# A change to a kernel

A Trainium2 kernel in Tile. Each change is traced through the code before it is run; then its result is given, and at the end why.

## The inputs

From the reference program:

~~~python
kernel_name = 'mk_adj_preln_d2_adj_512_c6f238'
~~~

The reference program's inputs, by name, type and shape:

~~~text
x: float32 [64, 256, 512]
adj: bool [64, 256, 256]
L0_gnn_map_w: float32 [512, 512]
L0_gnn_map_b: float32 [512]
L0_gnn_q_w: float32 [512, 512]
L0_gnn_q_b: float32 [512]
L0_gnn_k_w: float32 [512, 512]
L0_gnn_k_b: float32 [512]
L0_gnn_gcn_map_w: float32 [512, 512]
L0_gnn_gcn_map_b: float32 [512]
L0_gnn_gcn_W: float32 [64, 64]
L1_gnn_Wq: float32 [512, 256]
L1_gnn_Wk: float32 [512, 256]
L1_gnn_Wv: float32 [512, 256]
L1_gnn_Wo: float32 [256, 512]
L1_gnn_bo: float32 [512]
~~~

## The kernel

This version passes the check below.

~~~python
from contextlib import ExitStack
import concourse.bass as bass
import concourse.tile as tile
from concourse import mybir
from concourse.masks import make_identity
from concourse._compat import with_exitstack
F32 = mybir.dt.float32
BF16 = mybir.dt.bfloat16
I32 = mybir.dt.int32
U8 = mybir.dt.uint8
AF = mybir.ActivationFunctionType
ALU = mybir.AluOpType
AX = mybir.AxisListType
BIG = 2.0 ** 100
LN_EPS = 1e-5
COS_EPS = 1e-8
THRESHOLD = 0.1
SUM_MAX = 2.0 ** 60
class Weights:
    def __init__(self, nc, const, a):
        P, D, DH = 128, a["x"].shape[2], 64
        self.nc, self.const, self.a = nc, const, a
        self.ident = const.tile([P, P], F32, name="ident")
        make_identity(nc, self.ident)
        self.wm, self.bm = self.load_w("map_wT", "wm"), self.load_b("map_b", "bm")
        self.gt = const.tile([P, P], F32, name="gt")
        nc.vector.memset(self.gt, 0.0)
        for j in range(2):
            nc.scalar.dma_start(out=self.gt[j * DH:(j + 1) * DH, j * DH:(j + 1) * DH], in_=a["gcn_WT"])
        self.gb = const.tile([P, D // P], F32, name="gb")
        nc.scalar.dma_start(out=self.gb, in_=a["gcn_map_b"].rearrange("(c p) -> p c", p=P))
        self.ident_b = const.tile([P, P], BF16, name="ident_b")
        nc.vector.tensor_copy(self.ident_b, self.ident)
        self.ones = const.tile([P, DH], F32, name="ones")
        nc.vector.memset(self.ones, 1.0)
        self.blk32 = const.tile([P, 32], F32, name="blk32")
        nc.vector.memset(self.blk32, 0.0)
        self.sel = const.tile([P, 2, P], F32, name="sel")
        for j in range(2):
            nc.vector.memset(self.blk32[j * DH:(j + 1) * DH, j * 16:(j + 1) * 16], 1.0)
            for k in range(2):
                r = 32 * k + 16 * j
                nc.vector.tensor_add(self.sel[:, k, j * DH:(j + 1) * DH], self.ident[:, r:r + 1].to_broadcast([P, DH]),
                                     self.ident[:, r + DH:r + DH + 1].to_broadcast([P, DH]))
        self.wc = const.tile([P, D // P, D], F32, name="wc")
        self.bc = const.tile([P, D], F32, name="bc")
    def load_w(self, key, name):
        ap = self.a[key]
        t = self.const.tile([128, ap.shape[0] // 128, ap.shape[1]], F32, name=name)
        self.nc.gpsimd.dma_start(out=t, in_=ap.rearrange("(c p) f -> p c f", p=128))
        return t
    def load_seven(self, key, name):
        ap = self.a[key]
        half = ap.shape[0] // 2
        t = self.const.tile([128, 7, half // 128, half], F32, name=name)
        for n, (i, j) in enumerate(((0, 0), (1, 0), (1, 1), (0, 1))):
            block = ap[i * half:(i + 1) * half, j * half:(j + 1) * half]
            self.nc.gpsimd.dma_start(out=t[:, n], in_=block.rearrange("(c p) f -> p c f", p=128))
        return t
    def finish_seven(self, t):
        sub = self.nc.vector.tensor_sub
        sub(t[:, 5], t[:, 2], t[:, 3])
        sub(t[:, 3], t[:, 3], t[:, 0])
        sub(t[:, 4], t[:, 2], t[:, 3])
        sub(t[:, 6], t[:, 1], t[:, 4])
    def load_b(self, key, name):
        ap = self.a[key]
        t = self.const.tile([128, ap.shape[0] // 128], F32, name=name)
        self.nc.scalar.dma_start(out=t, in_=ap.rearrange("(c p) -> p c", p=128))
        return t
    def load_rest(self):
        self.wq, self.bq = self.load_seven("q_wT", "wq"), self.load_b("q_b", "bq")
        self.wk, self.bk = self.load_seven("k_wT", "wk"), self.load_b("k_b", "bk")
        self.wv1 = self.load_w("Wv", "wv1")
        self.wq1, self.wk1 = self.load_w("Wq", "wq1"), self.load_w("Wk", "wk1")
        self.wo1 = self.load_w("Wo", "wo1")
        bo = self.a["bo"]
        self.bo_b = self.const.tile([128, bo.shape[0]], F32, name="bo_b")
        self.nc.gpsimd.dma_start(out=self.bo_b, in_=bass.AP(tensor=bo.tensor, offset=bo.offset,
                                                            ap=[[0, 128], [1, bo.shape[0]]]))
    def load_folded(self, gws):
        gw = self.a["gcn_map_w"].rearrange("(c p) f -> p c f", p=128)
        for k, t in enumerate(gws):
            self.nc.gpsimd.dma_start(out=t, in_=gw[:, 2 * k:2 * k + 2, :])
    def fold(self, gws, gbb, bank):
        nc, P = self.nc, 128
        NKC = self.wc.shape[1]
        nc.vector.tensor_copy(gbb, self.gb[:, :, None].to_broadcast([P, NKC, P]))
        p = bank("p_bc", [P, NKC * P])
        for k in range(NKC):
            nc.tensor.matmul(p[:, k * P:(k + 1) * P], gbb[:, k, :], self.gt, start=True, stop=True)
        nc.vector.tensor_copy(self.bc, p)
        for c in range(NKC):
            p = bank(f"p_wc{c}", [P, NKC * P])
            for k in range(NKC):
                nc.tensor.matmul(p[:, k * P:(k + 1) * P], gws[k // 2][:, k % 2, c * P:(c + 1) * P], self.gt,
                                 start=True, stop=True)
            nc.vector.tensor_copy(self.wc[:, c, :], p)
@with_exitstack
def fast_path(ctx, tc, a, w, chk, out):
    nc = tc.nc
    x, adj = a["x"], a["adj"]
    B, S, D = x.shape
    P, DH = 128, 64
    H0, NKC = D // DH, D // P
    INNER = a["Wq"].shape[1]
    NIC = INNER // P
    NT = S // P
    SCALE = DH ** -0.5
    io = ctx.enter_context(tc.tile_pool(name="io", bufs=4))
    sb2 = ctx.enter_context(tc.tile_pool(name="sb2", bufs=2))
    sb1 = ctx.enter_context(tc.tile_pool(name="sb1", bufs=1))
    small = ctx.enter_context(tc.tile_pool(name="small", bufs=4))
    ring = ctx.enter_context(tc.tile_pool(name="ring", bufs=8, space=bass.MemoryType.PSUM))
    x_t = x.rearrange("b (t p) d -> b p t d", p=P)
    adj_t = adj.rearrange("b (t p) c -> b p t c", p=P)
    out_t = out.rearrange("b (t p) d -> b p t d", p=P)
    def bank(name, shape=(P, 2, S), dtype=F32):
        return ring.tile(list(shape), dtype, tag="bank", name=name)
    class Graph:
        pass
    def load(i):
        g = Graph()
        g.i, g.last, g.q, g.d = i, i == B - 1, {}, {}
        g.xs = io.tile([P, NT, D], F32, tag="xs", name=f"xs{i}")
        nc.sync.dma_start(out=g.xs, in_=x_t[i])
        g.ad = io.tile([P, NT, S], U8, tag="ad", name=f"ad{i}", bufs=3)
        nc.sync.dma_start(out=g.ad, in_=adj_t[i])
        return g
    def moments(g, tag):
        st = small.tile([P, NT, 6], F32, tag="st", name=f"st{tag}")
        g.mv = small.tile([P, NT, 2], F32, tag="mv", name=f"mv{tag}")
        for t in range(NT):
            nc.vector.bn_stats(st[:, t, :], g.xs[:, t, :])
            nc.vector.bn_aggr(g.mv[:, t, :], st[:, t, :])
        g.rs = small.tile([P, NT], F32, tag="rs", name=f"rs{tag}")
        nc.vector.tensor_scalar_add(g.rs, g.mv[:, :, 1], LN_EPS)
    def deviations(g):
        nc.scalar.activation(g.rs, g.rs, AF.Sqrt)
        nc.vector.reciprocal(g.rs, g.rs)
    def normalized(g, tag):
        g.xn = []
        for t in range(NT):
            xn = sb2.tile([P, D], F32, tag="xn", name=f"xn{tag}_{t}")
            nc.vector.tensor_scalar(xn, g.xs[:, t, :], g.mv[:, t, 0:1], g.rs[:, t:t + 1],
                                    op0=ALU.subtract, op1=ALU.mult)
            g.xn.append(xn)
    def turned(g, tag):
        hT = sb1.tile([P, NKC, S], F32, tag="hT", name=f"hT{tag}")
        for t, xn in enumerate(g.xn):
            p = bank(f"p_t{tag}_{t}", [P, NKC, P])
            for c in range(NKC):
                nc.tensor.transpose(p[:, c, :], xn[:, c * P:(c + 1) * P], w.ident)
            nc.scalar.activation(hT[:, :, t * P:(t + 1) * P], p, AF.Relu)
        return hT
    def features_first(wt, src, ms, name):
        p = bank(name)
        nk = wt.shape[1]
        for n, m in enumerate(ms):
            for c in range(nk):
                nc.tensor.matmul(p[:, n, :], wt[:, c, m * P:(m + 1) * P], src[:, c, :],
                                 start=(c == 0), stop=(c == nk - 1))
        return p
    HC = NKC // 2
    def left_factors(src, name):
        a = [src[:, HC * k:HC * (k + 1), t * P:(t + 1) * P] for t in range(2) for k in range(2)]
        ss = sb1.tile([P, 4, HC, P], F32, tag="wide", name=f"ss{name}")
        nc.gpsimd.tensor_add(ss[:, 0], a[2], a[3])
        nc.gpsimd.tensor_sub(ss[:, 1], ss[:, 0], a[0])
        nc.gpsimd.tensor_sub(ss[:, 2], a[0], a[2])
        nc.gpsimd.tensor_sub(ss[:, 3], a[1], ss[:, 1])
        return a + [ss[:, k] for k in range(4)]
    def seven_products(left, wt, bias, dst, name):
        a11, a12, a21, a22, s1, s2, s3, s4 = left
        pa = bank(f"{name}_a", [P, 2, HC, P])
        pb = bank(f"{name}_b", [P, 2, HC, P])
        pc = bank(f"{name}_c", [P, HC, P])
        opened = set()
        def product(p, region, block, src):
            for f in range(HC):
                for c in range(HC):
                    nc.tensor.matmul(region[:, f, :], wt[:, block, c, f * P:(f + 1) * P], src[:, c, :],
                                     start=p not in opened, stop=True, skip_group_check=True)
                    opened.add(p)
        def biased(region, features, what, bufs=2):
            t = sb1.tile([P, HC, P], F32, tag=f"u{what}", name=f"u{what}{name}", bufs=bufs)
            for f in range(HC):
                m = HC * features + f
                nc.scalar.activation(t[:, f, :], region[:, f, :], AF.Identity, bias=bias[:, m:m + 1])
            return t
        def out(tokens, features, x, y):
            nc.vector.tensor_add(dst[:, HC * features:HC * (features + 1), tokens * P:(tokens + 1) * P], x, y)
        product("a", pa[:, 0], 1, a12)
        p2 = biased(pa[:, 0], 0, 2, bufs=1)
        product("a", pa[:, 1], 0, a11)
        out(0, 0, pa[:, 1], p2)
        yield
        product("c", pc, 6, a22)
        p4 = biased(pc, 0, 4)
        yield
        product("b", pb[:, 0], 3, s1)
        p5 = biased(pb[:, 0], 1, 5)
        product("b", pb[:, 1], 2, s4)
        yield
        product("a", pa[:, 1], 4, s2)
        u4 = sb1.tile([P, HC, P], F32, tag="uu", name=f"uu{name}")
        nc.vector.tensor_add(u4, pa[:, 1], p5)
        out(0, 1, pb[:, 1], u4)
        yield
        product("a", pa[:, 1], 5, s3)
        out(1, 1, pa[:, 1], p5)
        out(1, 0, pa[:, 1], p4)
    def edges(g):
        g.adb = sb1.tile([P, NT, S], BF16, tag="adb", name=f"adb{g.i}")
        nc.gpsimd.tensor_copy(g.adb, g.ad)
        g.keep = small.tile([P, NT], F32, tag="keep", name=f"keep{g.i}")
        nc.gpsimd.tensor_scalar(g.keep, g.ad[:, :, 0], -1.0, 1.0, op0=ALU.mult, op1=ALU.add)
    def masks(g):
        pa = bank(f"p_a{g.i}", [P, NT, S], BF16)
        for j in range(NT):
            for t in range(NT):
                nc.tensor.transpose(pa[:, j, t * P:(t + 1) * P], g.adb[:, t, j * P:(j + 1) * P], w.ident_b)
        g.mask0 = sb2.tile([P, NT * S], BF16, tag="mask0", name=f"mask0_{g.i}")
        g.mask1 = sb2.tile([P, NT * S], BF16, tag="mask1", name=f"mask1_{g.i}", bufs=3)
        paf = pa.rearrange("p j q -> p (j q)")
        nc.scalar.copy(g.mask1, paf)
        nc.scalar.activation(g.mask0, paf, AF.Copy, scale=-1.0, bias=1.0)
    def mapped(g):
        g.mT = sb1.tile([P, NKC, S], F32, tag="mT", name=f"mT{g.i}")
        g.sq = []
        for n in range(NKC // 2):
            p = features_first(w.wm, g.hT, (2 * n, 2 * n + 1), f"p_m{g.i}_{n}")
            for m in (2 * n, 2 * n + 1):
                nc.vector.tensor_scalar_add(g.mT[:, m, :], p[:, m - 2 * n, :], w.bm[:, m:m + 1])
            sq = sb2.tile([P, 2, S], F32, tag="sq", name=f"sq{g.i}_{n}")
            nc.scalar.activation(sq, g.mT[:, 2 * n:2 * n + 2, :], AF.Square)
            g.sq.append(sq)
        g.left = left_factors(g.mT, f"q{g.i}")
    def messages(g, t):
        if t == 0:
            g.sem = sb1.tile([P, NT, D], F32, tag="sem", name=f"sem{g.i}")
        p = bank(f"p_s{g.i}_{t}", [P, D])
        for c in range(NKC):
            nc.tensor.matmul(p, g.hT[:, c, t * P:(t + 1) * P], w.wc[:, c, :], start=(c == 0), stop=(c == NKC - 1))
        nc.vector.tensor_add(g.sem[:, t, :], p, w.bc)
    def norms(g):
        p = bank(f"p_n{g.i}", [P, S])
        for c in range(NKC):
            nc.tensor.matmul(p[32 * c:32 * (c + 1), :], w.blk32, g.sq[c // 2][:, c % 2, :], start=True, stop=True)
        return p
    def lengths(g, p):
        g.rn = sb1.tile([P, S], F32, tag="rn", name=f"rn{g.i}")
        nc.vector.tensor_scalar_max(g.rn, p, COS_EPS * COS_EPS)
    def spread(g):
        ps = [bank(f"p_b{g.i}_{h}") for h in range(2)]
        for k in range(2):
            for h in range(2):
                r = slice(h * DH, (h + 1) * DH)
                nc.tensor.matmul(ps[h][:, k, :], w.sel[r, k, :], g.rn[r, :], start=True, stop=True)
        g.nT = sb1.tile([P, NKC, S], F32, tag="nT", name=f"nT{g.i}")
        for h in range(2):
            c = slice(2 * h, 2 * h + 2)
            nc.vector.tensor_mul(g.nT[:, c, :], g.mT[:, c, :], ps[h])
    def queries_and_keys(g):
        g.qT = sb1.tile([P, NKC, S], F32, tag="qT", name=f"qT{g.i}")
        g.kT = sb1.tile([P, NKC, S], F32, tag="kT", name=f"kT{g.i}")
        q = seven_products(g.left, w.wq, w.bq, g.qT, f"p_q{g.i}")
        k = seven_products(g.left, w.wk, w.bk, g.kT, f"p_k{g.i}")
        for step in (q, k, q, q, k, q, k, k, q, k):
            next(step, None)
    def products(rows, cols, c, name):
        ps = [bank(f"{name}_{s}", [P, NT, S]) for s in range(2)]
        for j in range(NT):
            for s in range(2):
                h = slice(s * DH, (s + 1) * DH)
                nc.tensor.matmul(ps[s][:, j, :], rows[h, c, j * P:(j + 1) * P], cols[h, c, :], start=True, stop=True)
        return ps
    def exps(ps, mask, name):
        e = sb2.tile([P, 2, NT * S], F32, tag="e", name=f"e{name}", bufs=6)
        for s, p in enumerate(ps):
            nc.scalar.activation(e[:, s, :], p.rearrange("p j q -> p (j q)"), AF.Exp, scale=SCALE)
        nc.vector.tensor_mul(e, e, mask[:, None, :].to_broadcast([P, 2, NT * S]))
        return e
    def far(ps, e, name):
        q = sb2.tile([P, 2, NT * S], F32, tag="a", name=f"a{name}", bufs=4)
        for s, p in enumerate(ps):
            nc.vector.scalar_tensor_tensor(q[:, s, :], p.rearrange("p j q -> p (j q)"), THRESHOLD, e[:, s, :],
                                           op0=ALU.is_gt, op1=ALU.mult)
        return q
    def halves(e, name):
        d = sb2.tile([P, 2, S], F32, tag="d", name=f"d{name}", bufs=6)
        nc.gpsimd.tensor_add(d, e[:, :, :S], e[:, :, S:])
        return d
    def weighed(av, n, vs, q, h0):
        for j in range(NT):
            for s in range(2):
                nc.tensor.matmul(av[s * DH:(s + 1) * DH, n, :], vs[:, j, (h0 + s) * DH:(h0 + s + 1) * DH],
                                 q[:, s, j * S:(j + 1) * S], start=(j == 0), stop=(j == NT - 1))
    def far_off(g, c, co):
        g.q[c] = far(co, g.e[c], f"{g.i}_{c}")
        if not g.last:
            nc.gpsimd.tensor_add(g.e[c], g.e[c], g.q[c])
            g.d[c] = halves(g.e[c], f"0_{g.i}_{c}")
    def values(g, n):
        av = bank(f"av{g.i}_{n}")
        for c in (2 * n, 2 * n + 1):
            weighed(av, c - 2 * n, g.sem, g.q[c], 2 * c)
        nc.scalar.activation(g.avs[:, 2 * n:2 * n + 2, :], av, AF.Relu)
    def sums(g):
        sm = bank(f"sm{g.i}")
        for n in range(2):
            for k in range(4):
                c, s = 2 * n + k // 2, k % 2
                if g.last:
                    parts = [t[:, s, j * S:(j + 1) * S] for t in (g.e[c], g.q[c]) for j in range(NT)]
                else:
                    parts = [g.d[c][:, s, :]]
                for m, part in enumerate(parts):
                    nc.tensor.matmul(sm[32 * k:32 * (k + 1), n, :], w.ones[:, :32], part,
                                     start=(m == 0), stop=(m == len(parts) - 1))
        nc.scalar.activation(g.sms, sm, AF.Copy, accum_out=chk[:, g.i, 0:1])
    def sums_back(g):
        rt = bank(f"rt{g.i}", [P, NT, 2, P])
        for t in range(NT):
            for n in range(2):
                nc.tensor.transpose(rt[:, t, n, :], g.sms[:, n, t * P:(t + 1) * P], w.ident)
        r = small.tile([P, NT * H0], F32, tag="r", name=f"r{g.i}")
        nc.vector.reciprocal(r, rt.rearrange("p t n (k r) -> p (t n k) r", r=32)[:, :, 0])
        rc = small.tile([P, NT * H0], F32, tag="rc", name=f"rc{g.i}")
        nc.scalar.activation(rc, r, AF.Copy, accum_out=chk[:, g.i, 1:2])
        g.rk = small.tile([P, NT, H0], F32, tag="rk", name=f"rk{g.i}")
        for t in range(NT):
            nc.vector.tensor_scalar_mul(g.rk[:, t, :], r[:, t * H0:(t + 1) * H0], g.keep[:, t:t + 1])
    def heads_back(g):
        for t in range(NT):
            p = bank(f"p_l{g.i}_{t}", [P, NKC, P])
            for c in range(NKC):
                nc.tensor.transpose(p[:, c, :], g.avs[:, c, t * P:(t + 1) * P], w.ident)
            o = sb2.tile([P, H0, DH], F32, tag="o", name=f"o{g.i}_{t}")
            nc.vector.tensor_mul(o, p.rearrange("p c (h d) -> p (c h) d", d=DH),
                                 g.rk[:, t, :, None].to_broadcast([P, H0, DH]))
            nc.gpsimd.tensor_add(g.xs[:, t, :], g.xs[:, t, :], o.rearrange("p h d -> p (h d)"))
    def values1(b):
        av = bank(f"av1_{b.i}")
        for c in range(NIC):
            weighed(av, c, b.v, b.e1[c], 2 * c)
        b.avs1 = sb1.tile([P, NIC, S], F32, tag="avs1", name=f"avs1_{b.i}")
        nc.scalar.copy(b.avs1, av)
    def sums1(b):
        zb = bank(f"zb{b.i}")
        for c in range(NIC):
            for s in range(2):
                parts = [b.e1[c][:, s, j * S:(j + 1) * S] for j in range(NT)] if b.last else [b.d1[c][:, s, :]]
                for m, part in enumerate(parts):
                    nc.tensor.matmul(zb[s * DH:(s + 1) * DH, c, :], w.ones, part,
                                     start=(m == 0), stop=(m == len(parts) - 1))
        b.z = sb1.tile([P, NIC, S], F32, tag="z", name=f"z{b.i}")
        nc.scalar.activation(b.z, zb, AF.Copy, accum_out=chk[:, b.i, 2:3])
    def divided(b):
        rz = b.rz = sb1.tile([P, NIC, S], F32, tag="rz", name=f"rz{b.i}")
        nc.vector.reciprocal(rz, b.z)
        b.oT = sb1.tile([P, NIC, S], F32, tag="oT", name=f"oT{b.i}")
        nc.vector.tensor_mul(b.oT, b.avs1, rz)
    def result(b, t):
        p = bank(f"p_o{b.i}_{t}", [P, D])
        for c in range(NIC):
            nc.tensor.matmul(p, b.oT[:, c, t * P:(t + 1) * P], w.wo1[:, c, :], start=(c == 0), stop=(c == NIC - 1))
        nc.vector.tensor_add(b.xs[:, t, :], p, b.xs[:, t, :])
    def period(i):
        g = graphs.get(i) if i < B else None
        b, nx, n2 = graphs.get(i - 1), graphs.get(i + 1), graphs.get(i + 2)
        if g:
            spread(g)
            g.e = [exps(products(g.kT, g.qT, c, f"sc0_{i}_{c}"), g.mask0, f"0_{i}_{c}") for c in range(NKC)]
        if nx:
            mapped(nx)
        co, sc = {}, {}
        for c in range(NKC):
            if g:
                co[c] = products(g.nT, g.nT, c, f"co{i}_{c}")
            if b and c == 1:
                sc = [products(b.k1T, b.q1T, k, f"sc1_{b.i}_{k}") for k in range(NIC)]
            if g and c < 2:
                far_off(g, c, co[c])
        if b:
            b.e1 = [exps(sc[k], b.mask1, f"1_{b.i}_{k}") for k in range(NIC)]
            if not b.last:
                b.d1 = [halves(b.e1[k], f"1_{b.i}_{k}") for k in range(NIC)]
        if g:
            far_off(g, 2, co[2])
            far_off(g, 3, co[3])
        if nx:
            queries_and_keys(nx)
        if n2:
            edges(n2)
            moments(n2, f"0_{n2.i}")
        if b:
            values1(b)
            sums1(b)
            divided(b)
        if g:
            g.avs = sb1.tile([P, NKC, S], F32, tag="wide", name=f"avs{i}")
            g.sms = sb1.tile([P, 2, S], F32, tag="sms", name=f"sms{i}")
            values(g, 0)
            values(g, 1)
            sums(g)
        if nx:
            p_n = norms(nx)
        if b:
            nc.scalar.activation(b.z, b.rz, AF.Copy, accum_out=chk[:, b.i, 3:4])
        if b:
            result(b, 0)
        if g:
            sums_back(g)
            heads_back(g)
        if nx:
            lengths(nx, p_n)
            messages(nx, 0)
        if g:
            moments(g, f"1_{i}")
            deviations(g)
        if n2:
            deviations(n2)
        if g:
            normalized(g, f"1_{i}")
        if nx:
            nc.scalar.activation(nx.rn, nx.rn, AF.Sqrt)
            nc.vector.reciprocal(nx.rn, nx.rn)
            messages(nx, 1)
        if g:
            hT = turned(g, f"1_{i}")
            for t in range(NT):
                nc.gpsimd.tensor_add(g.xs[:, t, :], g.xs[:, t, :], w.bo_b)
        if n2:
            normalized(n2, f"0_{n2.i}")
        if b:
            result(b, 1)
            nc.sync.dma_start(out=out_t[b.i], in_=b.xs)
        if i + 3 < B:
            graphs[i + 3] = load(i + 3)
        if g:
            g.v = sb1.tile([P, NT, INNER], F32, tag="v", name=f"v{i}")
            p = bank(f"p_v{i}", [P, NT, INNER])
            for t in range(NT):
                for c in range(NKC):
                    nc.tensor.matmul(p[:, t, :], hT[:, c, t * P:(t + 1) * P], w.wv1[:, c, :],
                                     start=(c == 0), stop=(c == NKC - 1))
            nc.scalar.copy(g.v, p)
            g.q1T = sb1.tile([P, NIC, S], F32, tag="q1T", name=f"q1T{i}")
            g.k1T = sb1.tile([P, NIC, S], F32, tag="k1T", name=f"k1T{i}")
            nc.scalar.copy(g.q1T, features_first(w.wq1, hT, range(NIC), f"p_q1{i}"))
            nc.scalar.copy(g.k1T, features_first(w.wk1, hT, range(NIC), f"p_k1{i}"))
        if n2:
            masks(n2)
            n2.hT = turned(n2, f"0_{n2.i}")
    with tc.manual_schedule():
        graphs = {0: load(0)}
        gws = [sb2.tile([P, 2, D], F32, tag="e", name=f"gw{k}", bufs=6) for k in range(2)]
        w.load_folded(gws)
        graphs.update({n: load(n) for n in range(1, min(3, B))})
        w.load_rest()
        def first(n):
            edges(graphs[n])
            moments(graphs[n], f"0_{n}")
            deviations(graphs[n])
            normalized(graphs[n], f"0_{n}")
            masks(graphs[n])
            graphs[n].hT = turned(graphs[n], f"0_{n}")
        first(0)
        g = graphs[0]
        mapped(g)
        w.fold(gws, sb2.tile([P, NKC, P], F32, tag="o", name="gbb"), bank)
        for t in (w.wq, w.wk):
            w.finish_seven(t)
        p_n = norms(g)
        lengths(g, p_n)
        nc.scalar.activation(g.rn, g.rn, AF.Sqrt)
        nc.vector.reciprocal(g.rn, g.rn)
        messages(g, 0)
        messages(g, 1)
        queries_and_keys(g)
        if B > 1:
            first(1)
        for i in range(B + 1):
            period(i)
@with_exitstack
def general_path(ctx, tc, a, w, out):
    nc = tc.nc
    x, adj = a["x"], a["adj"]
    B, S, D = x.shape
    P, DH = 128, 64
    H0, NKC = D // DH, D // P
    INNER = a["Wq"].shape[1]
    H1, NIC = INNER // DH, INNER // P
    NT = S // P
    SCALE = DH ** -0.5
    one = ctx.enter_context(tc.tile_pool(name="gone", bufs=1))
    wq = one.tile([P, NKC, D], F32, tag="gwq", name="gwq")
    nc.sync.dma_start(out=wq, in_=a["q_wT"].rearrange("(c p) f -> p c f", p=P))
    wk = one.tile([P, NKC, D], F32, tag="gwk", name="gwk")
    nc.sync.dma_start(out=wk, in_=a["k_wT"].rearrange("(c p) f -> p c f", p=P))
    two = ctx.enter_context(tc.tile_pool(name="gtwo", bufs=2))
    small = ctx.enter_context(tc.tile_pool(name="gsmall", bufs=4))
    ps2 = ctx.enter_context(tc.tile_pool(name="gps2", bufs=2, space=bass.MemoryType.PSUM))
    ps1 = ctx.enter_context(tc.tile_pool(name="gps1", bufs=4, space=bass.MemoryType.PSUM))
    blk = one.tile([P, P], F32, tag="gblk", name="gblk")
    nc.vector.memset(blk, 0.0)
    for j in range(P // DH):
        nc.vector.memset(blk[j * DH:(j + 1) * DH, j * DH:(j + 1) * DH], 1.0)
    x_t = x.rearrange("b (t p) d -> p (b t) d", p=P)
    adj_t = adj.rearrange("b (t p) c -> p (b t) c", p=P)
    out_t = out.rearrange("b (t p) d -> p (b t) d", p=P)
    def bank(name, shape):
        return ps1.tile(shape, F32, tag="gbank", name=name)
    def norm_relu_T(xs, tag):
        hT = one.tile([P, NKC, S], F32, tag="ghT", name=f"ghT{tag}")
        for t in range(NT):
            st = small.tile([P, 6], F32, tag="gst", name=f"gst{tag}_{t}")
            mv = small.tile([P, 2], F32, tag="gmv", name=f"gmv{tag}_{t}")
            rs = small.tile([P, 1], F32, tag="grs", name=f"grs{tag}_{t}")
            nc.vector.bn_stats(st, xs[:, t, :])
            nc.vector.bn_aggr(mv, st)
            nc.vector.tensor_scalar_add(rs, mv[:, 1:2], LN_EPS)
            nc.scalar.activation(rs, rs, AF.Sqrt)
            nc.vector.reciprocal(rs, rs)
            xn = two.tile([P, D], F32, tag="gxn", name=f"gxn{tag}_{t}")
            nc.vector.tensor_scalar(xn, xs[:, t, :], mv[:, 0:1], rs, op0=ALU.subtract, op1=ALU.mult)
            p = bank(f"gp_t{tag}_{t}", [P, NKC, P])
            for c in range(NKC):
                nc.tensor.transpose(p[:, c, :], xn[:, c * P:(c + 1) * P], w.ident)
            nc.scalar.activation(hT[:, :, t * P:(t + 1) * P], p, AF.Relu)
        return hT
    def features_first(wt, src, m, name):
        p = bank(name, [P, S])
        nk = wt.shape[1]
        for c in range(nk):
            nc.tensor.matmul(p, wt[:, c, m * P:(m + 1) * P], src[:, c, :], start=(c == 0), stop=(c == nk - 1))
        return p
    def tokens_first(wt, src, t, name):
        nk, width = wt.shape[1], wt.shape[2]
        p = bank(name, [P, width])
        for c in range(nk):
            nc.tensor.matmul(p, src[:, c, t * P:(t + 1) * P], wt[:, c, :], start=(c == 0), stop=(c == nk - 1))
        return p
    def exp_scores(neg, qT, kT, t, c0, name, sums=None):
        sc = ps2.tile([P, 2, 2, S], F32, tag="gsc", name=f"gsc{name}")
        for s in range(2):
            nc.tensor.matmul(sc[:, s], w.ident_b, neg[:, t:t + 1, :].to_broadcast([P, 2, S]),
                             start=True, stop=False)
        for i in range(2):
            for s in range(2):
                nc.tensor.matmul(sc[:, s, i, :], qT[s * DH:(s + 1) * DH, c0 + i, t * P:(t + 1) * P],
                                 kT[s * DH:(s + 1) * DH, c0 + i, :], start=False, stop=(i == 1))
        mx = small.tile([P, 2, 2], F32, tag="gmx", name=f"gmx{name}")
        nc.vector.tensor_reduce(mx, sc, AX.X, ALU.max)
        nc.vector.tensor_scalar_mul(mx, mx, -SCALE)
        e = two.tile([P, 2, 2, S], F32, tag="ge", name=f"ge{name}")
        for s in range(2):
            for i in range(2):
                j = 2 * i + s
                nc.scalar.activation(e[:, s, i, :], sc[:, s, i, :], AF.Exp, bias=mx[:, s, i:i + 1], scale=SCALE,
                                     accum_out=None if sums is None else sums[:, j:j + 1])
        return e
    def mix(e, v, h0, name):
        eT = two.tile([P, 2, 2, NT, P], F32, tag="geT", name=f"geT{name}")
        for s in range(2):
            p = bank(f"gp_eT{name}_{s}", [P, 2, NT, P])
            for i in range(2):
                for k in range(NT):
                    nc.tensor.transpose(p[:, i, k, :], e[:, s, i, k * P:(k + 1) * P], w.ident)
            nc.vector.tensor_copy(eT[:, s], p)
        av = bank(f"gp_av{name}", [P, 4, DH + 1])
        for i in range(2):
            for s in range(2):
                j = 2 * i + s
                for k in range(NT):
                    nc.tensor.matmul(av[:, j, :], eT[:, s, i, k, :], v[:, k, h0 + j, :],
                                     start=(k == 0), stop=(k == NT - 1))
        return av
    with tc.For_i(0, B) as b:
        xs = one.tile([P, NT, D], F32, tag="gxs", name="gxs")
        nc.sync.dma_start(out=xs, in_=x_t[:, bass.ds(b * NT, NT), :])
        ad = one.tile([P, NT, S], U8, tag="gad", name="gad")
        nc.sync.dma_start(out=ad, in_=adj_t[:, bass.ds(b * NT, NT), :])
        neg0 = one.tile([P, NT, S], BF16, tag="gneg0", name="gneg0")
        nc.gpsimd.tensor_scalar(neg0, ad, -BIG, 0.0, op0=ALU.mult, op1=ALU.add)
        neg1 = one.tile([P, NT, S], BF16, tag="gneg1", name="gneg1")
        nc.gpsimd.tensor_scalar(neg1, ad, -1.0, BIG, op0=ALU.add, op1=ALU.mult)
        keep = one.tile([P, NT], F32, tag="gkeep", name="gkeep")
        nc.gpsimd.tensor_scalar(keep, ad[:, :, 0], -1.0, 1.0, op0=ALU.mult, op1=ALU.add)
        hT = norm_relu_T(xs, "0")
        mT = one.tile([P, NKC, S], F32, tag="gmT", name="gmT")
        nT = one.tile([P, NKC, S], F32, tag="gnT", name="gnT")
        for m in range(NKC):
            p = features_first(w.wm, hT, m, f"gp_m{m}")
            nc.vector.tensor_scalar_add(mT[:, m, :], p, w.bm[:, m:m + 1])
        sem = one.tile([P, NT, H0, DH + 1], F32, tag="gsem", name="gsem")
        nc.gpsimd.memset(sem[:, :, :, DH:], 1.0)
        for t in range(NT):
            p = tokens_first(w.wc, hT, t, f"gp_s{t}")
            nc.vector.tensor_add(sem[:, t, :, :DH], p.rearrange("p (h d) -> p h d", d=DH),
                                 w.bc.rearrange("p (h d) -> p h d", d=DH))
        for m in range(NKC):
            sq = two.tile([P, S], F32, tag="gsq", name=f"gsq{m}")
            nc.gpsimd.tensor_mul(sq, mT[:, m, :], mT[:, m, :])
            p = bank(f"gp_n{m}", [P, S])
            nc.tensor.matmul(p, blk, sq, start=True, stop=True)
            rn = two.tile([P, S], F32, tag="grn", name=f"grn{m}")
            nc.vector.tensor_scalar_max(rn, p, COS_EPS * COS_EPS)
            nc.scalar.activation(rn, rn, AF.Sqrt)
            nc.vector.reciprocal(rn, rn)
            nc.gpsimd.tensor_mul(nT[:, m, :], mT[:, m, :], rn)
        qT = one.tile([P, NKC, S], F32, tag="gqT", name="gqT")
        kT = one.tile([P, NKC, S], F32, tag="gkT", name="gkT")
        for m in range(NKC):
            p = features_first(wq, mT, m, f"gp_q{m}")
            nc.scalar.activation(qT[:, m, :], p, AF.Identity, bias=w.bq[:, m:m + 1])
            p = features_first(wk, mT, m, f"gp_k{m}")
            nc.vector.tensor_scalar_add(kT[:, m, :], p, w.bk[:, m:m + 1])
        for t in range(NT):
            for g in range(H0 // 4):
                name = f"0_{t}_{g}"
                zs = small.tile([P, 4], F32, tag="gzs", name=f"gzs{name}")
                e = exp_scores(neg0, qT, kT, t, 2 * g, name, sums=zs)
                co = ps2.tile([P, 2, 2, S], F32, tag="gsc", name=f"gco{name}")
                for c in range(2):
                    for s in range(2):
                        nc.tensor.matmul(co[:, s, c, :],
                                         nT[s * DH:(s + 1) * DH, 2 * g + c, t * P:(t + 1) * P],
                                         nT[s * DH:(s + 1) * DH, 2 * g + c, :], start=True, stop=True)
                nc.vector.scalar_tensor_tensor(e, co, THRESHOLD, e, op0=ALU.is_gt, op1=ALU.mult)
                av = mix(e, sem, 4 * g, name)
                r = small.tile([P, 4], F32, tag="gr", name=f"gr{name}")
                nc.vector.scalar_tensor_tensor(r, av[:, :, DH], keep[:, t:t + 1], zs, op0=ALU.mult, op1=ALU.add)
                nc.vector.reciprocal(r, r)
                nc.vector.tensor_scalar_mul(r, r, keep[:, t:t + 1])
                o = two.tile([P, 4, DH], F32, tag="go", name=f"go{name}")
                nc.vector.scalar_tensor_tensor(o, av[:, :, :DH], 0.0, r[:, :, None].to_broadcast([P, 4, DH]),
                                               op0=ALU.max, op1=ALU.mult)
                xg = xs[:, t, g * 4 * DH:(g + 1) * 4 * DH]
                nc.gpsimd.tensor_add(xg, xg, o.rearrange("p h d -> p (h d)"))
        hT = norm_relu_T(xs, "1")
        for t in range(NT):
            nc.gpsimd.tensor_add(xs[:, t, :], xs[:, t, :], w.bo_b)
        q1T = one.tile([P, NIC, S], F32, tag="gq1T", name="gq1T")
        k1T = one.tile([P, NIC, S], F32, tag="gk1T", name="gk1T")
        for m in range(NIC):
            nc.scalar.copy(q1T[:, m, :], features_first(w.wq1, hT, m, f"gp_q1{m}"))
            nc.vector.tensor_copy(k1T[:, m, :], features_first(w.wk1, hT, m, f"gp_k1{m}"))
        v = one.tile([P, NT, H1, DH + 1], F32, tag="gv", name="gv")
        nc.gpsimd.memset(v[:, :, :, DH:], 1.0)
        for t in range(NT):
            p = tokens_first(w.wv1, hT, t, f"gp_v{t}")
            nc.scalar.copy(v[:, t, :, :DH], p.rearrange("p (h d) -> p h d", d=DH))
        for t in range(NT):
            name = f"1_{t}"
            e = exp_scores(neg1, q1T, k1T, t, 0, name)
            av = mix(e, v, 0, name)
            r = small.tile([P, 4], F32, tag="gr", name=f"gr{name}")
            nc.vector.reciprocal(r, av[:, :, DH])
            o = two.tile([P, 4, DH], F32, tag="go", name=f"go{name}")
            nc.vector.tensor_mul(o, av[:, :, :DH], r[:, :, None].to_broadcast([P, 4, DH]))
            of = o.rearrange("p h d -> p (h d)")
            p = bank(f"gp_oT{name}", [P, NIC, P])
            for c in range(NIC):
                nc.tensor.transpose(p[:, c, :], of[:, c * P:(c + 1) * P], w.ident)
            oT = two.tile([P, NIC, P], F32, tag="goT", name=f"goT{name}")
            nc.scalar.copy(oT, p)
            p = bank(f"gp_o{name}", [P, D])
            for c in range(NIC):
                nc.tensor.matmul(p, oT[:, c, :], w.wo1[:, c, :], start=(c == 0), stop=(c == NIC - 1))
            y = two.tile([P, D], F32, tag="gy", name=f"gy{name}")
            nc.vector.tensor_add(y, p, xs[:, t, :])
            nc.sync.dma_start(out=out_t[:, bass.ds(b * NT + t, 1), :], in_=y[:, None, :])
@with_exitstack
def two_layer_kernel(
    ctx: ExitStack,
    tc: tile.TileContext,
    x: bass.AP,
    adj: bass.AP,
    map_wT: bass.AP,
    map_b: bass.AP,
    q_wT: bass.AP,
    q_b: bass.AP,
    k_wT: bass.AP,
    k_b: bass.AP,
    gcn_map_w: bass.AP,
    gcn_map_b: bass.AP,
    gcn_WT: bass.AP,
    Wq: bass.AP,
    Wk: bass.AP,
    Wv: bass.AP,
    Wo: bass.AP,
    bo: bass.AP,
    out: bass.AP,
):
    nc = tc.nc
    a = dict(x=x, adj=adj, map_wT=map_wT, map_b=map_b, q_wT=q_wT, q_b=q_b, k_wT=k_wT, k_b=k_b,
             gcn_map_w=gcn_map_w, gcn_map_b=gcn_map_b, gcn_WT=gcn_WT, Wq=Wq, Wk=Wk, Wv=Wv, Wo=Wo, bo=bo)
    P = 128
    const = ctx.enter_context(tc.tile_pool(name="const", bufs=1))
    w = Weights(nc, const, a)
    B = x.shape[0]
    chk = const.tile([P, B, 4], F32, name="chk")
    nc.vector.memset(chk, 0.0)
    fast_path(tc, a, w, chk, out)
    bad = const.tile([1, 1], I32, name="bad")
    with tc.tile_pool(name="fps", bufs=1, space=bass.MemoryType.PSUM) as psum:
        nc.vector.tensor_single_scalar(chk, chk, SUM_MAX, op=ALU.is_le)
        ok = const.tile([P, 1], F32, name="ok")
        nc.vector.tensor_reduce(ok, chk, AX.XY, ALU.min)
        p = psum.tile([1, P], F32, name="p_ok")
        nc.tensor.transpose(p, ok, w.ident)
        low = const.tile([1, 1], F32, name="low")
        nc.vector.tensor_reduce(low, p, AX.X, ALU.min)
        nc.vector.tensor_scalar(bad, low, -1.0, 1.0, op0=ALU.mult, op1=ALU.add)
    with tc.If(nc.values_load(bad[0:1, 0:1]) > 0):
        general_path(tc, a, w, out)
_INS = ["x", "adj", "L0_gnn_map_w", "L0_gnn_map_b", "L0_gnn_q_w", "L0_gnn_q_b", "L0_gnn_k_w", "L0_gnn_k_b",
        "L0_gnn_gcn_map_w", "L0_gnn_gcn_map_b", "L0_gnn_gcn_W", "L1_gnn_Wq", "L1_gnn_Wk", "L1_gnn_Wv",
        "L1_gnn_Wo", "L1_gnn_bo"]
_TRANSPOSED = {"L0_gnn_map_w", "L0_gnn_q_w", "L0_gnn_k_w", "L0_gnn_gcn_W"}
def kernel(**inputs):
    import numpy as _np
    import concourse.bacc as _bacc
    import concourse.tile as _tile
    from concourse import mybir as _mybir
    from concourse.bass_utils import run_bass_kernel_spmd as _run
    nc = _bacc.Bacc("TRN2", target_bir_lowering=False, num_devices=1)
    arrays, args = {}, []
    for name in _INS:
        a = _np.asarray(inputs[name])
        a = _np.ascontiguousarray(a.T if name in _TRANSPOSED else a)
        arrays[f"in_{name}_dram"] = a
        args.append(nc.dram_tensor(f"in_{name}_dram", a.shape, _mybir.dt.from_np(a.dtype), kind="ExternalInput").ap())
    o = nc.dram_tensor("out_0_dram", inputs["x"].shape, _mybir.dt.float32, kind="ExternalOutput").ap()
    with _tile.TileContext(nc) as tc:
        two_layer_kernel(tc, *args, o)
    r = _run(nc, [arrays], core_ids=[0])
    return r.results[0]["out_0_dram"]
~~~

## The check

Each version is built for the chip and then run in the instruction-level simulator with its race detector on. The run must end, and the outputs must be finite and agree with the reference within bounds. A version can fail by a data race, a semaphore race, a deadlock, NaN or inf, wrong values, a read of memory that it has not written, or a refusal by the build. The simulator fills memory that was never written with NaN and refuses most reads of bytes that still belong to an earlier tile. Tile gives a tile its slot at its first write; tiles of one tag take their slots in the order in which the code first writes them, while other ready work may be reordered; a deadlock over slots is found when the kernel is built.

## Change 1, to the kernel above

~~~diff
--- before.py
+++ after.py
@@ -121,7 +121,7 @@
         pass
     def load(i):
         g = Graph()
-        g.i, g.last, g.q, g.d = i, i == B - 1, {}, {}
+        g.i, g.last, g.e, g.d = i, i == B - 1, {}, {}
         g.xs = io.tile([P, NT, D], F32, tag="xs", name=f"xs{i}")
         nc.sync.dma_start(out=g.xs, in_=x_t[i])
         g.ad = io.tile([P, NT, S], U8, tag="ad", name=f"ad{i}", bufs=3)
@@ -146,7 +146,7 @@
                                     op0=ALU.subtract, op1=ALU.mult)
             g.xn.append(xn)
     def turned(g, tag):
-        hT = sb1.tile([P, NKC, S], F32, tag="hT", name=f"hT{tag}")
+        hT = sb2.tile([P, NKC, S], F32, tag="hT", name=f"hT{tag}")
         for t, xn in enumerate(g.xn):
             p = bank(f"p_t{tag}_{t}", [P, NKC, P])
             for c in range(NKC):
@@ -164,7 +164,7 @@
     HC = NKC // 2
     def left_factors(src, name):
         a = [src[:, HC * k:HC * (k + 1), t * P:(t + 1) * P] for t in range(2) for k in range(2)]
-        ss = sb1.tile([P, 4, HC, P], F32, tag="wide", name=f"ss{name}")
+        ss = sb1.tile([P, 4, HC, P], F32, tag="ss", name=f"ss{name}")
         nc.gpsimd.tensor_add(ss[:, 0], a[2], a[3])
         nc.gpsimd.tensor_sub(ss[:, 1], ss[:, 0], a[0])
         nc.gpsimd.tensor_sub(ss[:, 2], a[0], a[2])
@@ -172,9 +172,6 @@
         return a + [ss[:, k] for k in range(4)]
     def seven_products(left, wt, bias, dst, name):
         a11, a12, a21, a22, s1, s2, s3, s4 = left
-        pa = bank(f"{name}_a", [P, 2, HC, P])
-        pb = bank(f"{name}_b", [P, 2, HC, P])
-        pc = bank(f"{name}_c", [P, HC, P])
         opened = set()
         def product(p, region, block, src):
             for f in range(HC):
@@ -182,34 +179,35 @@
                     nc.tensor.matmul(region[:, f, :], wt[:, block, c, f * P:(f + 1) * P], src[:, c, :],
                                      start=p not in opened, stop=True, skip_group_check=True)
                     opened.add(p)
-        def biased(region, features, what, bufs=2):
-            t = sb1.tile([P, HC, P], F32, tag=f"u{what}", name=f"u{what}{name}", bufs=bufs)
+        def biased(region, features, what):
+            t = sb2.tile([P, HC, P], F32, tag=f"u{what}", name=f"u{what}{name}")
             for f in range(HC):
                 m = HC * features + f
                 nc.scalar.activation(t[:, f, :], region[:, f, :], AF.Identity, bias=bias[:, m:m + 1])
             return t
         def out(tokens, features, x, y):
             nc.vector.tensor_add(dst[:, HC * features:HC * (features + 1), tokens * P:(tokens + 1) * P], x, y)
-        product("a", pa[:, 0], 1, a12)
-        p2 = biased(pa[:, 0], 0, 2, bufs=1)
-        product("a", pa[:, 1], 0, a11)
-        out(0, 0, pa[:, 1], p2)
+        p24 = bank(f"{name}_24", [P, 2, HC, P])
+        product("24", p24[:, 0], 1, a12)
+        product("24", p24[:, 1], 6, a22)
+        p2 = biased(p24[:, 0], 0, 2)
+        p4 = biased(p24[:, 1], 0, 4)
         yield
-        product("c", pc, 6, a22)
-        p4 = biased(pc, 0, 4)
+        pz = bank(f"{name}_z", [P, HC, P])
+        product("z", pz, 0, a11)
+        out(0, 0, pz, p2)
+        p53 = bank(f"{name}_53", [P, 2, HC, P])
+        product("53", p53[:, 0], 3, s1)
+        product("53", p53[:, 1], 2, s4)
+        p5 = biased(p53[:, 0], 1, 5)
+        product("z", pz, 4, s2)
+        u4 = sb2.tile([P, HC, P], F32, tag="uu", name=f"uu{name}")
+        nc.vector.tensor_add(u4, pz, p5)
+        out(0, 1, p53[:, 1], u4)
         yield
-        product("b", pb[:, 0], 3, s1)
-        p5 = biased(pb[:, 0], 1, 5)
-        product("b", pb[:, 1], 2, s4)
-        yield
-        product("a", pa[:, 1], 4, s2)
-        u4 = sb1.tile([P, HC, P], F32, tag="uu", name=f"uu{name}")
-        nc.vector.tensor_add(u4, pa[:, 1], p5)
-        out(0, 1, pb[:, 1], u4)
-        yield
-        product("a", pa[:, 1], 5, s3)
-        out(1, 1, pa[:, 1], p5)
-        out(1, 0, pa[:, 1], p4)
+        product("z", pz, 5, s3)
+        out(1, 1, pz, p5)
+        out(1, 0, pz, p4)
     def edges(g):
         g.adb = sb1.tile([P, NT, S], BF16, tag="adb", name=f"adb{g.i}")
         nc.gpsimd.tensor_copy(g.adb, g.ad)
@@ -238,7 +236,7 @@
         g.left = left_factors(g.mT, f"q{g.i}")
     def messages(g, t):
         if t == 0:
-            g.sem = sb1.tile([P, NT, D], F32, tag="sem", name=f"sem{g.i}")
+            g.sem = sb2.tile([P, NT, D], F32, tag="sem", name=f"sem{g.i}")
         p = bank(f"p_s{g.i}_{t}", [P, D])
         for c in range(NKC):
             nc.tensor.matmul(p, g.hT[:, c, t * P:(t + 1) * P], w.wc[:, c, :], start=(c == 0), stop=(c == NKC - 1))
@@ -261,13 +259,12 @@
         for h in range(2):
             c = slice(2 * h, 2 * h + 2)
             nc.vector.tensor_mul(g.nT[:, c, :], g.mT[:, c, :], ps[h])
-    def queries_and_keys(g):
+    def queries(g):
         g.qT = sb1.tile([P, NKC, S], F32, tag="qT", name=f"qT{g.i}")
+        return seven_products(g.left, w.wq, w.bq, g.qT, f"p_q{g.i}")
+    def keys(g):
         g.kT = sb1.tile([P, NKC, S], F32, tag="kT", name=f"kT{g.i}")
-        q = seven_products(g.left, w.wq, w.bq, g.qT, f"p_q{g.i}")
-        k = seven_products(g.left, w.wk, w.bk, g.kT, f"p_k{g.i}")
-        for step in (q, k, q, q, k, q, k, k, q, k):
-            next(step, None)
+        return seven_products(g.left, w.wk, w.bk, g.kT, f"p_k{g.i}")
     def products(rows, cols, c, name):
         ps = [bank(f"{name}_{s}", [P, NT, S]) for s in range(2)]
         for j in range(NT):
@@ -281,12 +278,10 @@
             nc.scalar.activation(e[:, s, :], p.rearrange("p j q -> p (j q)"), AF.Exp, scale=SCALE)
         nc.vector.tensor_mul(e, e, mask[:, None, :].to_broadcast([P, 2, NT * S]))
         return e
-    def far(ps, e, name):
-        q = sb2.tile([P, 2, NT * S], F32, tag="a", name=f"a{name}", bufs=4)
+    def far(ps, e):
         for s, p in enumerate(ps):
-            nc.vector.scalar_tensor_tensor(q[:, s, :], p.rearrange("p j q -> p (j q)"), THRESHOLD, e[:, s, :],
+            nc.vector.scalar_tensor_tensor(e[:, s, :], p.rearrange("p j q -> p (j q)"), THRESHOLD, e[:, s, :],
                                            op0=ALU.is_gt, op1=ALU.mult)
-        return q
     def halves(e, name):
         d = sb2.tile([P, 2, S], F32, tag="d", name=f"d{name}", bufs=6)
         nc.gpsimd.tensor_add(d, e[:, :, :S], e[:, :, S:])
@@ -297,24 +292,23 @@
                 nc.tensor.matmul(av[s * DH:(s + 1) * DH, n, :], vs[:, j, (h0 + s) * DH:(h0 + s + 1) * DH],
                                  q[:, s, j * S:(j + 1) * S], start=(j == 0), stop=(j == NT - 1))
     def far_off(g, c, co):
-        g.q[c] = far(co, g.e[c], f"{g.i}_{c}")
+        far(co, g.e[c])
         if not g.last:
-            nc.gpsimd.tensor_add(g.e[c], g.e[c], g.q[c])
-            g.d[c] = halves(g.e[c], f"0_{g.i}_{c}")
+            for j in range(NT):
+                nc.gpsimd.tensor_add(g.d[c], g.d[c], g.e[c][:, :, j * S:(j + 1) * S])
     def values(g, n):
         av = bank(f"av{g.i}_{n}")
         for c in (2 * n, 2 * n + 1):
-            weighed(av, c - 2 * n, g.sem, g.q[c], 2 * c)
+            weighed(av, c - 2 * n, g.sem, g.e[c], 2 * c)
         nc.scalar.activation(g.avs[:, 2 * n:2 * n + 2, :], av, AF.Relu)
     def sums(g):
         sm = bank(f"sm{g.i}")
         for n in range(2):
             for k in range(4):
                 c, s = 2 * n + k // 2, k % 2
+                parts = [g.d[c][:, s, :]]
                 if g.last:
-                    parts = [t[:, s, j * S:(j + 1) * S] for t in (g.e[c], g.q[c]) for j in range(NT)]
-                else:
-                    parts = [g.d[c][:, s, :]]
+                    parts += [g.e[c][:, s, j * S:(j + 1) * S] for j in range(NT)]
                 for m, part in enumerate(parts):
                     nc.tensor.matmul(sm[32 * k:32 * (k + 1), n, :], w.ones[:, :32], part,
                                      start=(m == 0), stop=(m == len(parts) - 1))
@@ -371,7 +365,9 @@
         b, nx, n2 = graphs.get(i - 1), graphs.get(i + 1), graphs.get(i + 2)
         if g:
             spread(g)
-            g.e = [exps(products(g.kT, g.qT, c, f"sc0_{i}_{c}"), g.mask0, f"0_{i}_{c}") for c in range(NKC)]
+            for c in range(NKC):
+                g.e[c] = exps(products(g.kT, g.qT, c, f"sc0_{i}_{c}"), g.mask0, f"0_{i}_{c}")
+                g.d[c] = halves(g.e[c], f"0_{i}_{c}")
         if nx:
             mapped(nx)
         co, sc = {}, {}
@@ -390,7 +386,12 @@
             far_off(g, 2, co[2])
             far_off(g, 3, co[3])
         if nx:
-            queries_and_keys(nx)
+            messages(nx, 0)
+            q = queries(nx)
+            next(q)
+            next(q)
+            messages(nx, 1)
+            next(q, None)
         if n2:
             edges(n2)
             moments(n2, f"0_{n2.i}")
@@ -406,16 +407,20 @@
             sums(g)
         if nx:
             p_n = norms(nx)
+            k = keys(nx)
+            next(k)
         if b:
             nc.scalar.activation(b.z, b.rz, AF.Copy, accum_out=chk[:, b.i, 3:4])
-        if b:
-            result(b, 0)
         if g:
             sums_back(g)
             heads_back(g)
         if nx:
+            next(k)
             lengths(nx, p_n)
-            messages(nx, 0)
+        if b:
+            result(b, 0)
+        if nx:
+            next(k, None)
         if g:
             moments(g, f"1_{i}")
             deviations(g)
@@ -426,7 +431,6 @@
         if nx:
             nc.scalar.activation(nx.rn, nx.rn, AF.Sqrt)
             nc.vector.reciprocal(nx.rn, nx.rn)
-            messages(nx, 1)
         if g:
             hT = turned(g, f"1_{i}")
             for t in range(NT):
@@ -478,7 +482,9 @@
         nc.vector.reciprocal(g.rn, g.rn)
         messages(g, 0)
         messages(g, 1)
-        queries_and_keys(g)
+        q, k = queries(g), keys(g)
+        for step in (q, k, q, k, q, k):
+            next(step, None)
         if B > 1:
             first(1)
         for i in range(B + 1):
~~~

### Trace

1. The diff, in order.
- `load`: `g.q` goes, `g.e` starts as a dict.
- `turned`: tag `hT` moves from 1 slot to 2.
- `left_factors`: `ss` leaves tag `wide` for its own tag `ss`, 1 slot.
- `seven_products`: banks pa/pb/pc become `p24`, `pz`, `p53`, written on demand with two yields; `u2`, `u4`, `u5`, `uu` sit in `sb2` with 2 slots.
- `messages`: `sem` has 2 slots.
- `queries_and_keys` splits into `queries` and `keys`.
- `far` writes over `e`; tag `a` goes. `far_off` adds `e` halves into `g.d[c]`; `values` reads `g.e`; `sums` uses `g.d` plus `g.e` when last.
- `period`: `halves` follows each `exps`; messages, query steps, key steps and `result(b, 0)` move. The setup steps six times.

2. Space, with S=256, D=512 and INNER taken as 256, in bytes per partition. Added: `hT` 4096, `ss` 4096, `sem` 4096, second slots for `u2` and `uu` 2048, together 14336. Removed: tag `a`, 4 x 4096 = 16384. The sum is 2048 bytes below the version that builds. PSUM remains one ring of 8 banks. `p24` and `p53` are 2 x 2 x 128 x 4 = 2048 bytes, exactly one bank; `pz` is 1024. Space closes.

3. Are the products still the same sums? `pz` takes block 0 on `a11`, then block 4 on `s2`, then block 5 on `s3`, as `pa[:, 1]` did. `out(0, 0, pz, p2)` reads after the first, `u4` after the second, and the two final outs after the third. `p24[:, 1]` carries block 6 on `a22`, formerly `pc`. `p53` carries blocks 3 and 2. Each factor and destination matches the old pairing.

4. The written-bits. In `product("24", p24[:, 0], ...)` only the very first matmul has start=True; the key "24" then enters `opened`. The Trainium skill's PSUM page says such a matmul clears the bits of the whole 2 KiB bank on the quadrants written, and M=128 covers all four. So f=0,c=0 overwrites, c=1 adds, f=1,c=0 finds clear bits and overwrites, and the same holds in `p24[:, 1]`. For `pz`, the second call has start=False with bits set, so it adds, as intended. `p53` has its own key. `opened` is local to each generator, so q and k banks do not share keys.

5. Can two engines meet in one bank? `p24` is filled by TensorE, then read twice by ScalarE. In `p53`, ScalarE reads half 0 for `p5`; VectorE reads half 1 in `out(0, 1, ...)` only after `u4`, which needs `p5`. `pz` is read by VectorE between TensorE writes to the same tile, a dependency that Tile records. No unordered pair appears.

6. Generator steps. Two yields give three segments. In `period`: `next(q)`, `next(q)`, `next(q, None)`, and likewise for k. The first two cannot raise StopIteration; the third ends the body. The setup calls each three times. `g.qT` and `g.kT` are created before the generator starts. Every segment runs.

7. Bank ring: can a live bank stop its own release? In the `c` loop, after `far_off(g, 1)`, the live banks are `sc` 4 + co[2] 2 + co[3] 2 = 8, and no further bank is written before `exps` and `far_off` read them. Then `p_s` 0, `q_24`, `q_z`, `q_53`, `p_s` 1: `q_z` spans two newer banks. The longest span is `p_n`: between its writes and `lengths` come `k_24`, `rt`, `p_l` 0, `p_l` 1, `k_z`, `k_53`, which is six newer banks, seven including itself, even counted as strict rotation. `result(b, 0)` makes the eighth, after `lengths`. `k_z` spans `k_53` and `p_o`. In the setup, `q_24`, `k_24`, `q_z`, `q_53`, `k_z`, `k_53` are six. The ring does not lock.

8. The slots of `e` and `d`, 6 each. Period i writes four `g.e` and four `g.d` at the start, then two `e1` and, unless b is last, two `d1`: exactly 6. Readers `values1`, `sums1`, `values` and `sums` all come before the next period's first `exps`. In period 0 the two `gws` in tag `e` have been read by `fold`. When g is last its `d` tiles are still written by `halves`, so `parts = [g.d[c][:, s, :]]` reads written bytes. When b is last, `sums1` uses `e1`.

9. In-place `far`: does the denominator see the right data? `halves` on GpSimd reads the masked `e` at the start; `far` then overwrites `e` from VectorE, a write after a read that Tile tracks on the tile. Then `d` = sum of halves of e, plus the two halves of the thresholded e. The old value was halves(e + q), the same sum in another rounding order. For last: d plus two q parts, against the old four parts. The output and input patterns of `far` are identical, so the overlap is element on element. GpSimd touches only SBUF, and each core stays in its own partitions.

10. `hT`: the write order is 0_0, 0_1, then 1_0, 0_2, 1_1, 0_3. 1_0 takes 0_0's slot, last read by the setup's `messages(g, 1)`. 0_2 takes 0_1's, last read in period 0 by `messages(nx, 1)`, well before `turned`. 1_1 takes 1_0's, read by v, q1 and k1 in period 0. The last periods only drop writers.

11. `sem`: sem1 is written in period 0 before `values(g)` reads sem0, which the second slot permits. sem2 in period 1 replaces sem0, whose reads ended in period 0. Had one slot remained, this would lock; it does not.

12. `ss`, `mT`, `qT`, `kT`, one slot each. `ss` and `mT` for nx are read by the last key segment in period i; `mapped` writes the next ones in period i+1. `spread` of period i+1 reads `mT` before that. `qT` and `kT` are overwritten after the `exps` products of the same period. `avs` alone uses `wide`. `u4` and `u5` live to the end of a generator; two slots hold q and k in the setup.

13. Names and moves: no `g.q[` use remains, and `biased` calls match its signature. `messages(nx, 0)` reads `w.wc`, made in `fold`. `lengths` follows `norms`, and precedes the Sqrt on `nx.rn`. `result(b, 0)` still follows `divided`.

14. Weighing: the riskiest new accesses are the in-place `far` over `e`, closed by the earlier `halves` read and the tracked dependency, and the early `sem` write, closed by its second slot. No fault was found; the forecast is a pass.

Verdict before the run: it passes the check (chance of passing: 91 in 100).

### Result

The version passed the check.

## Why change 1 passed

A near version deadlocked:

~~~text
DeadlockException: Deadlock detected!
Tile avs0_616 (needed by I-627, InstActivation from kernel.py::303) is waiting for a slot of tag 'wide' of pool 'sb1' (bufs=1); all of that tag's slots are held by ssq1_499.
If the tiles on a line above must be live at the same time, raise bufs= for their tag or give some of them another tag.
  line 743, in kernel: with _tile.TileContext(nc) as tc:
~~~

From that version to this one:

~~~diff
--- before.py
+++ after.py
@@ -165,5 +165,5 @@
     def left_factors(src, name):
         a = [src[:, HC * k:HC * (k + 1), t * P:(t + 1) * P] for t in range(2) for k in range(2)]
-        ss = sb1.tile([P, 4, HC, P], F32, tag="wide", name=f"ss{name}")
+        ss = sb1.tile([P, 4, HC, P], F32, tag="ss", name=f"ss{name}")
         nc.gpsimd.tensor_add(ss[:, 0], a[2], a[3])
         nc.gpsimd.tensor_sub(ss[:, 1], ss[:, 0], a[0])
~~~

The easiest place to break was `ss` for the next graph. Before the change, `queries_and_keys(nx)` issued every product on it before `values(g, 0)` first wrote `avs`, so both could share one slot of tag `wide`.

The change puts `k = keys(nx)` and all its steps after `values` and `sums`. In period 0, graph 1's `ss` is thus still needed by key products on `s1`, `s4`, `s2` and `s3`, while `avs0` has already been written and read.

The near version kept `tag="wide"` for `ss`. Its message says that `avs0_616`, needed by I-627, waits for a slot of `wide` with bufs=1, held by `ssq1_499`. The order in the code completes the cycle: the remaining key products follow the work that needs `avs0`. The message does not name them; they are the likely unreleased readers.

`tag="ss"` removes the cycle: `avs0` takes the `wide` slot while `ssq1` stays in its own. One slot of `ss` is enough, because `mapped` writes the next `ss` only in the following period, after the last key segment.

The deciding rule comes from the message and the code: tiles live together need separate slots. Steps on that order close the other risks: two `sem` slots, ring spans of at most eight banks, and `halves` before the in-place `far`. A chip run is not run.

The trace in hindsight. The forecast was right. The deciding place was reached only in part: step 12 says "`avs` alone uses `wide`" and places the last `ss` read in the key segment, yet never sets that read against `values(g, 0)` in the same period. Step 14 ranks `far` and `sem` as riskiest and leaves this overlap out.

Step 12 is false in "`ss` and `mT` for nx are read by the last key segment": that segment's only product takes `s3`, which is `ss[:, 2]`. The last key product on `mT` is block 0 on `a11`, in the second segment. Step 7's "The longest span is `p_n`" holds only outside the `c` loop: there the span from the first `sc` bank to `co[3]` is all eight banks, as the step's own sum shows.

The counts in steps 2, 7 and 8 recompute. The pass settles for the build that ring, `e`, `d`, `hT` and `sem` slots do not lock.

To carry over. When part of a helper moves past another tile's first write, list every tile the moved part still reads and check that none shares a single-slot tag with that other tile.
